# A change to a kernel

A Trainium2 kernel in raw Bass. Each change is traced through the code before it is run; then its result is given, and at the end why.

## The inputs

The reference program's inputs, by name, type and shape:

~~~text
x: float32 [1, 1024, 128]
ctx_1024: float32 [1, 6404, 128]
g_xattn: float32 [1]
g_ffn: float32 [1]
L0_xattn_Wq: float32 [128, 128]
L0_xattn_Wkv: float32 [16, 128]
L0_xattn_Wc: float32 [128, 128]
L0_ffn_rW1: float32 [128, 512]
L0_ffn_rb1: float32 [512]
L0_ffn_rW2: float32 [512, 512]
L0_ffn_rb2: float32 [512]
L0_ffn_rW3: float32 [512, 8]
L0_ffn_rb3: float32 [8]
L0_ffn_eW1: float32 [8, 128, 512]
L0_ffn_eb1: float32 [8, 512]
L0_ffn_eW2: float32 [8, 512, 128]
L0_ffn_eb2: float32 [8, 128]
~~~

## The kernel

This version passes the check below. Parts that the changes do not touch are left out, as marked.

~~~python
from contextlib import ExitStack
import concourse.bass as bass
from concourse import mybir
# ... lines 4 to 9 stand in the diff
AX = mybir.AxisListType
P = 128
D = 128
TOK = 1024
NT = TOK // P
M = 6404
# ... lines 16 to 19 left out
HALF = 512
NL = TOK // HALF
# ... lines 22 to 24 left out
KH = HID // P
E, TOPK = 8, 2
CAP = int(TOK / E * 1.25)
SLOTS = E * CAP
NS = SLOTS // P
SENT = 4
NG, GH = 4, 4
RS = 32
W = 256
NQ = TOK // W
TQ = W // P
HB = HALF // W
NCH = 8
CH_ENDS = [2 * -(-PAIRS * (c + 1) // (2 * NCH)) for c in range(NCH)]
CHUNKS = [(0 if c == 0 else CH_ENDS[c - 1], CH_ENDS[c]) for c in range(NCH)]
CHUNK = max(e - b for b, e in CHUNKS)
MID = CHUNKS[NCH // 2][0]
NKG = -(-PAIRS // HALF)
LOWEST = -3.0e38
SEARCHED = NT - 2
# ... lines 45 to 50 stand in the diff
    kv = ctx_mem.rearrange("a m d -> (a m) d")
    kv_pairs = ctx_mem.rearrange("a (r two) d -> (a r) (two d)", two=2)
    xf = x.rearrange("a l d -> (a l) d")
    outf = out.rearrange("a l d -> (a l) d")
    with ExitStack() as stack:
        def sb(name, shape, dt=F32):
            return stack.enter_context(nc.sbuf_tensor(name, shape, dt))
        def sem(name):
            return stack.enter_context(nc.semaphore(name))
        ps = stack.enter_context(nc.psum_tensor("ps", [P, 8 * HALF], F32))
        def bank(b, n=1):
            return ps[:, b * HALF:(b + n) * HALF]
        ident = sb("ident", [P, P])
        ones = sb("ones", [P, P])
        below = sb("below", [P, P])
        x_sb = sb("x_sb", [P, NT, D])
        consts = sb("consts", [P, HALF])
        C_WQ, C_WC, C_WKV, C_B, C_ROW = 0, 128, 256, 272, 320
# ... lines 69 to 80 left out
        iota8 = sb("iota8", [P, E])
# ... lines 82 to 88 left out
        rw3_sb = sb("rw3_sb", [P, KH, RS])
        fold = sb("fold", [P, E])
        with ExitStack() as found:
# ... lines 92 to 94 left out
            pick_s = found.enter_context(nc.sbuf_tensor("pick_s", [P, NT + 1, NEAR], F32R))
        ew1_sb = sb("ew1_sb", [P, E, HID])
        ew2_sb = sb("ew2_sb", [P, E, KH, D])
        iota1 = sb("iota1", [P, NEAR])
        thr = sb("thr", [P, NS])
# ... lines 100 to 130 left out
        at = sba("at", [P, 2], U32)
# ... lines 132 to 185 left out
        probs = [s[:, 0:GH * W].rearrange("p (j l) -> p j l", j=GH)
                 for s in (kv_flat, kv_flat[:, GH * W:], kv_flat[:, 20 * W:], id_row)]
        av = kv_flat[:, 8 * W:16 * W].rearrange("p (a g l) -> p a g l", a=2, g=NG)
        mem = kv_flat[:, 16 * W:16 * W + TOK].rearrange("p (t d) -> p t d", t=NT)
        memT = kv_flat[:, 16 * W + TOK:16 * W + 2 * TOK]
        k_dense = kv_flat[:, 0:TOK]
        kd_dense = kv_flat[:, TOK:TOK + HALF]
        memT_d = kv_flat[:, 16 * W + 2 * TOK:16 * W + 2 * TOK + HALF]
        rise = kv_flat[:, 8 * W:8 * W + 4 * HALF].rearrange("p (b k) -> p b k", b=4)
# ... lines 195 to 201 left out
        routed = sb("routed", [P, NS, D])
        dT = sb("dT", [P, SLOTS])
        hh = sb("hh", [P, 2, KH, CAP])
        eoT = sb("eoT", [P, SLOTS])
        with ExitStack() as hidden:
            h1_hi = hidden.enter_context(nc.sbuf_tensor("h1_hi", [P, KH, HALF], F32R))
# ... lines 208 to 230 stand in the diff
        tok1_i = sb("tok1_i", [P, TOK], mybir.dt.int32)
        tok1_row = sb("tok1_row", [P, TOK])
# ... lines 233 to 246 stand in the diff
        away = sb("away", [P, NS])
        away_f = sb("away_f", [P, NS])
        away_row = sb("away_row", [P, NS], U32)
        sent = sb("sent", [P, SENT, D])
        back = sb("back", [P, TOPK, NT, D])
        tok_row = sb("tok_row", [P, NS], U32)
        xn_rows = nc.dram_tensor("xn_rows", [TOK, D], F32)
        home = nc.dram_tensor("home", [TOPK * TOK + SENT * P, D], F32)
        eo = sb("eo", [P, NS, 2, D], F32R)
        acc = sb("acc", [P, NT, D])
        fin = sb("fin", [P, NT, D])
        router_parts = fin[:].rearrange("p t d -> p (t d)")
        s_x = [sem(f"x_loaded{half}") for half in range(NL)]; s_kv = [sem(f"kv_loaded{j}") for j in range(6)]
# ... lines 260 to 281 left out
        s_dve = sem("dve_step"); s_dveb = sem("dve_attention_step"); s_pool = sem("pool_step")
# ... lines 283 to 285 left out
        s_rz = sem("router_columns_zeroed"); s_rp = sem("router_chunk_products"); s_rps = sem("router_chunks_copied"); s_fold = sem("fold_ready")
        s_r = sem("router_logits"); s_m8 = sem("router_sorted"); s_e8 = sem("router_exp")
        s_mask = sem("mask_ready"); s_pos = sem("positions_ready"); s_tok = sem("token_numbers_ready")
        s_xst = sem("xn_rows_stored"); s_pb = sem("place_picks_ready"); s_iw = sem("info_weights_ready"); s_pw = sem("weight_picks_ready"); s_inw = sem("info_weights_product"); s_in = sem("info_product")
        s_tokr = sem("slot_rows_ready"); s_rt = [sem(f"routed{j}_gathered") for j in range(3)]
# ... lines 291 to 362 left out
        LOW_AT = {2: [0], 4: [1, 2], 6: [3]}
        SECOND_HALF = ((0, HI), (1, HI), (0, LO), (1, LO), (2, HI), (2, LO), (3, HI), (3, LO))
        def rows_at(s):
            return [(layer, k) for layer, k, part in HIDDEN_AT.get(s, ()) if part == LO]
        U0 = 6 * HALF + 400
# ... lines 368 to 373 stand in the diff
        def by_count(eng, emit):
            with eng.register("rows_" + str(eng.engine).split(".")[-1]) as reg:
                eng.wait_ge(s_count, 1)
                eng.reg_load(reg, n_rows[0:1, 0:1])
                n = eng.snap(reg, min_val=1, max_val=TOK)
# ... lines 379 to 386 left out
        def _(sp):
            for half in range(NL):
# ... lines 389 to 403 left out
            def minus_max_rows(T):
                for q, done in enumerate(max_turns(T)):
                    sp.wait_ge(s_p1u, done)
# ... lines 407 to 412 left out
                    if q == 0:
# ... lines 414 to 416 left out
                        sp.dma_start(rw3_sb[:, :, 0:E], rW3.rearrange("(k p) n -> p k n", p=P)).then_inc(s_w, 16)
# ... lines 418 to 439 left out
        def _(pool):
            n = [0]
            def link(ins):
                n[0] += 1
                ins.then_inc(s_pool, 1)
                pool.wait_ge(s_pool, n[0])
# ... lines 446 to 456 left out
            pool.memset(rw3_sb[:], 0.0).then_inc(s_rz, 1)
            pool.wait_ge(s_xn, NT // 2)
            for j in range(6):
                pool.wait_ge(s_kv[j], 16)
                r, tiles = (P, slice(j * KV_PIECE, (j + 1) * KV_PIECE)) if j < 5 else (TAIL, slice(NKV - 1, NKV))
                pool.tensor_tensor(kv_nat[0:r, tiles, 1, :], kv_nat[0:r, tiles, 1, :], kv_nat[0:r, tiles, 0, :],
                                   ALU.subtract).then_inc(s_kd, 1)
            link(pool.iota(iota8_i[:], pattern=[[1, E]], base=0, channel_multiplier=0))
            pool.tensor_copy(iota8[:], iota8_i[:]).then_inc(s_const, 1)
# ... lines 466 to 474 left out
            pool.tensor_scalar(first_row[:], rr[:], float(NCH), None, ALU.mult).then_inc(s_const, 1)
# ... lines 476 to 522 left out
            def index_of(i):
# ... lines 524 to 529 left out
                pool.tensor_scalar(diag[:], ident[:], idxf[:, i:i + 1], None, ALU.mult).then_inc(s_diag, 1)
# ... lines 531 to 571 left out
            def gather(T):
# ... lines 573 to 584 left out
                for k in range(KH + 1):
# ... lines 586 to 589 left out
                    pool.tensor_tensor(lo, raw, hi.bitcast(F32), ALU.subtract).then_inc(s_rws, 1)
                pool.wait_ge(s_rws, KH + 1)
            def gather_rows(T):
# ... lines 593 to 599 left out
                r = slice(3 * RS, 4 * RS)
# ... lines 601 to 608 left out
            by_count(pool, gather)
            for half in range(NL):
                pool.wait_ge(s_ve, NL + half + 1)
                t = slice(4 * half, 4 * half + 4)
                pool.tensor_tensor(rstd[:, t], var_eps[:, t], minus_half[:, t], ALU.pow).then_inc(s_rstd, 1)
# ... lines 614 to 626 stand in the diff
            pool.tensor_copy(tok1_row[:], tok1_i[:]).then_inc(s_tok, 1)
            pool.wait_ge(s_xst, 16 * NL)
            pool.wait_ge(s_tokr, 1)
            def send(t):
                pool.wait_ge(s_sent, t + 1)
# ... lines 632 to 634 left out
            for t in range(NS):
                if t >= 3:
                    pool.wait_ge(s_dT, t - 2)
                pool.indirect_dma_start(out=routed[:, t, :], out_offset=None, in_=xn_rows[:, :],
                                        in_offset=bass.IndirectOffsetOnAxis(ap=tok_row[:, t:t + 1], axis=0)
# ... lines 640 to 647 left out
        def _(act):
# ... lines 649 to 659 left out
            act.copy(consts[:, 0:D], ps[:, 3 * HALF:3 * HALF + D]).then_inc(s_cs, 1)
# ... lines 661 to 691 left out
            for i in range(NT):
# ... lines 693 to 713 left out
                if i == 0:
                    copy_q_nat(0)
                    act.wait_ge(s_cT, 2)
                    act.copy(consts[:, D:C_ROW + 10], ps[:, 7 * HALF + D:7 * HALF + C_ROW + 10]).then_inc(s_cs, 1)
                    act.wait_ge(s_cs, 2)
                    act.activation(gates[:], consts[:, C_ROW + E:C_ROW + E + 2], ACT.Tanh).then_inc(s_cs, 1)
# ... lines 720 to 741 left out
            def hidden_rows(layer, half, k):
                src, done, to, c = ((s_h1, s_h1s, h1_hi[:, k, :], C_B + E * KH) if layer == 1 else
# ... lines 744 to 746 left out
                act.activation(to, bank(n % 4), ACT.Relu, bias=consts[:, c + k:c + k + 1]).then_inc(done, 1)
# ... lines 748 to 752 left out
            def near_keys(T):
                block2, n = slice(2 * RS, 3 * RS), T * P
                act.wait_ge(s_cnt, 1)
                act.activation(copies, ps[:, CN:CN + NT].unsqueeze(2).broadcast_to([P, NT, P]), ACT.Identity,
                               bias=ones[:, 0:1]).then_inc(s_cp, 1)
# ... lines 758 to 806 left out
            def attention_act(T):
# ... lines 808 to 817 left out
                def copy_av(group):
# ... lines 819 to 822 left out
                    act.copy(av[:, q % 2, g, :], ps[:, 6 * HALF:6 * HALF + W]).then_inc(s_avc, 1)
                for period in range(1, NQ + 2):
                    for s in range(steps):
# ... lines 826 to 843 left out
                        if period == NQ + 1 and s == 0:
                            act.wait_ge(s_xT, NL + 1)
# ... lines 846 to 850 left out
            act.wait_ge(s_xT, NL + 2)
# ... lines 852 to 857 left out
            act.wait_ge(s_m8, NL)
# ... lines 859 to 865 left out
            for e in range(E + 2):
                for k in (range(KH) if e < E else ()):
# ... lines 868 to 871 left out
                    act.activation(hh[:, e % 2, k, :], ps[:, b * HALF:b * HALF + CAP], ACT.Relu,
                                   bias=consts[:, C_B + KH * e + k:C_B + KH * e + k + 1]).then_inc(s_e1s, 1)
                    if k == KH // 2 - 1 and e + 1 < E:
                        copy_routed(e + 1)
                if e >= 2 and e - 2 in groups:
                    act.wait_ge(s_iw, 1)
                    act.wait_ge(s_eT, groups.index(e - 2) + 1)
                    for n, t in enumerate(done_with[e - 2]):
                        row = ps[:, 6 * HALF + n * P:6 * HALF + (n + 1) * P]
                        if t < SENT:
                            act.activation(sent[:, t, :], row, ACT.Identity, scale=info[:, 1, t:t + 1]).then_inc(s_sent, 1)
                        else:
                            act.activation(eo[:, t, 0, :], row, ACT.Identity, scale=info[:, 1, t:t + 1]).then_inc(s_eh, 1)
        @block.vector
        def _(dve):
            n = [0]
            def link(ins):
                n[0] += 1
                ins.then_inc(s_dve, 1)
                dve.wait_ge(s_dve, n[0])
            def normalise(src, tiles, phase):
                dve.wait_ge(s_rstd, phase)
                for i in tiles:
                    dve.tensor_scalar(xn[:, i, :], src[:, i, :], mv[:, i, 0:1], rstd[:, i:i + 1],
                                      ALU.subtract, ALU.mult).then_inc(s_xn, 1)
            link(dve.memset(best[:], LOWEST))
            for half in range(NL):
                dve.wait_ge(s_x[half], 16)
                for i in range(4 * half, 4 * half + 4):
                    n[0] += 1
                    dve.bn_stats(stats[:, i, :], x_sb[:, i, :]).then_inc(s_dve, 1)
                dve.wait_ge(s_dve, n[0])
                for i in range(4 * half, 4 * half + 4):
                    n[0] += 1
                    dve.bn_aggr(mv[:, i, :], stats[:, i, :]).then_inc(s_dve, 1)
                dve.wait_ge(s_dve, n[0])
# ... lines 908 to 910 left out
            def kvt_lows(jobs):
                for k in jobs:
# ... lines 913 to 915 left out
                    dve.tensor_tensor(kvt_lo[part][:, cols], ps[:, (6 + part) * HALF:(6 + part) * HALF + cols.stop - cols.start],
                                      kvt_hi[part][:, cols], ALU.subtract).then_inc(s_klo, 1)
            def low_q(half):
                dve.wait_ge(s_qhi, half + 1)
                cols = slice(half * HALF, (half + 1) * HALF)
                dve.tensor_tensor(q_lo[:, cols], bank(q_bank[half]), q_hi[:, cols], ALU.subtract).then_inc(s_qlo, 1)
# ... lines 922 to 924 left out
            def dot_of(i):
                dve.wait_ge(s_dots, i + 1)
                dve.tensor_reduce(dot[:, i % 2:i % 2 + 1], apart_q[:], AX.X, ALU.add).then_inc(s_dot, 1)
# ... lines 928 to 935 left out
            def picks_of_tokens(t0, t1):
                for t in range(t0, t1):
                    dve.tensor_scalar(pick_s[:, t, :], iota1[:], slot[:, t:t + 1], None, ALU.is_equal).then_inc(s_pk, 1)
# ... lines 939 to 958 left out
            for i in range(NT):
                b2 = i % 2
                for c, (start, end) in enumerate(CHUNKS):
# ... lines 962 to 978 left out
                    if c == 3 and i >= SEARCHED:
                        dve.wait_ge(s_scu, m + 1)
                        link(dve.max(best8[:, b2, 0, :], best[:, b2, 1, :]))
                        dve.max_index(at8[:, b2, 0, :], best8[:, b2, 0, :], m_all[b2][:, 0:MID]).then_inc(s_idx, 1)
# ... lines 983 to 1002 left out
                else:
                    link(dve.max(best8[:, b2, 1, :], best[:, b2, 2, :]))
                    dve.max_index(at8[:, b2, 1, :], best8[:, b2, 1, :], m_all[b2][:, MID:PAIRS]).then_inc(s_idx, 1)
                    n[0] += 1
                    dve.tensor_tensor(later[:], best8[:, b2, 1, 0:1], best8[:, b2, 0, 0:1], ALU.is_gt).then_inc(s_dve, 1)
# ... lines 1008 to 1024 left out
            dve.tensor_scalar(diag[:], ident[:], idxf[:, i:i + 1], None, ALU.mult).then_inc(s_diag, 1)
# ... lines 1026 to 1040 left out
            dve.tensor_scalar(pick_s[:, i, :], iota1[:], slot[:, i:i + 1], None, ALU.is_equal).then_inc(s_dve, 1)
            picks_of_tokens(EARLY + 1, NT - 1)
            dve.wait_ge(s_dve, n[0])
# ... lines 1044 to 1046 left out
            def near_keys(T):
                n, hk = T * P, T * P // 2
                dve.wait_ge(s_mTs, T)
                dve.tensor_tensor(memT_d[:, 0:hk], memT[:, hk:n], memT[:, 0:hk], ALU.subtract).then_inc(s_md, 1)
# ... lines 1051 to 1055 left out
                dve.tensor_copy(k_blk[0:RS, 0, 0:n], k_dense[0:RS, 0:n]).then_inc(s_kb, 1)
# ... lines 1057 to 1064 left out
            def far_rows(link, n):
# ... lines 1066 to 1078 left out
                for i in range(NT):
                    dve.tensor_scalar(pick_p[:, i, :], iota1[:, 0:P], slot_p[:, i:i + 1], None, ALU.is_equal).then_inc(s_pk, 1)
# ... lines 1081 to 1088 left out
                dve.sem_inc(s_idxc, 1)
            def far_keys(link, n):
# ... lines 1091 to 1117 left out
                dve.tensor_tensor(v_ext[:, 0:T, 0:DH], ps[:, 4 * HALF:4 * HALF + T * DH].rearrange("p (t d) -> p t d", t=T),
                                  weight_v[:, 0:T].unsqueeze(2).broadcast_to([P, T, DH]), ALU.mult).then_inc(s_vx, 1)
# ... lines 1120 to 1127 left out
            def low_xn(half):
                dve.wait_ge(s_xTs, NL + half + 1)
                dve.tensor_tensor(xn_lo[:], bank(4 + half), xn_hi[:], ALU.subtract).then_inc(s_xl, 1)
            def low_rows(half, k):
                m, pair_of = KH * half + k, KH // 2 * half + k // 2 + 1
                dve.wait_ge(s_h1s, m + 1)
                if k % 2 == 0:
# ... lines 1135 to 1139 left out
                    dve.wait_ge(s_h1f, pair_of)
                else:
                    dve.wait_ge(s_h1fa, pair_of)
                dve.tensor_tensor(h1_lo[:, k, :], h1_f[:, k % 2, :], h1_hi[:, k, :].bitcast(F32), ALU.subtract
                                  ).then_inc(s_h1l, 1)
            def attention_dve(T):
                n = [0]
                def link(ins):
                    n[0] += 1
                    ins.then_inc(s_dveb, 1)
                    dve.wait_ge(s_dveb, n[0])
# ... lines 1151 to 1158 left out
                def near_values():
# ... lines 1160 to 1163 left out
                    dve.tensor_tensor(v_ext[:, 0:T, 0:DH], ps[:, U0 + 8:U0 + 8 + T * DH].rearrange("p (t d) -> p t d", t=T),
                                      weight_v[:, 0:T].unsqueeze(2).broadcast_to([P, T, DH]), ALU.mult).then_inc(s_vx, 1)
                def max_job(m):
# ... lines 1167 to 1178 left out
                    elif unit is not None:
# ... lines 1180 to 1182 left out
                        dve.tensor_reduce(to, sc, AX.X, ALU.max).then_inc(s_p1u, 1)
                    else:
# ... lines 1185 to 1187 left out
                        dve.scalar_tensor_tensor(out=nm_lo[:, c], in0=mt, scalar=-1.0, in1=nm_hi[:, c].bitcast(F32),
                                                 op0=ALU.mult, op1=ALU.subtract).then_inc(s_p1u, 1)
# ... lines 1190 to 1193 left out
                for period in range(1, NQ + 2):
                    for s in range(steps):
                        if period >= 2 and s >= 2 and s % 2 == 0 and (s - 2) // 4 < TQ:
                            i = TQ * (period - 2) + (s - 2) // 4
                            if (s - 2) % 4 == 0:
# ... lines 1199 to 1201 left out
                                dve.tensor_tensor(att[:].rearrange("p (h d) -> p h d", h=H), a[:, :, 0:DH],
                                                  rden[:].unsqueeze(2).broadcast_to([P, H, DH]), ALU.mult
# ... lines 1204 to 1215 left out
                        if period == NQ and s == 1:
                            normalise(x1, range(4), NL + 1)
# ... lines 1218 to 1223 left out
                            max_job(m)
            by_count(dve, attention_dve)
            normalise(x1, range(4, NT), NL + 2)
            low_xn(1)
            for k in range(KH):
# ... lines 1229 to 1298 stand in the diff
            link(dve.tensor_scalar(rs8[:], rs8[:], gates[:, 1:2], None, ALU.mult))
# ... lines 1300 to 1312 stand in the diff
            link(dve.tensor_copy(weight_b[:, 1], weight_r[:, 0]))
            link(dve.tensor_tensor(weight_r[:, 1], weight_r[:, 0], weight_b[:, 1], ALU.subtract))
            link(dve.tensor_copy(weight_b[:, 2], weight_r[:, 1]))
            for k in range(3):
                last = dve.tensor_tensor(pick_w[:, :, k, :], pick_a[:],
                                         weight_b[:, k, :].unsqueeze(2).broadcast_to([P, kt, NS]), ALU.mult)
            last = dve.tensor_copy(pick_w[:, NT:, 3, :], pick_a[:, NT:, :])
            last.then_inc(s_pw, 1)
            dve.wait_ge(s_inw, 1)
            link(dve.tensor_copy(info_w[:].rearrange("p k s -> p (k s)"), ps[:, 6 * HALF:6 * HALF + 4 * NS]))
            link(dve.tensor_tensor(info_s[:], info_w[:, 0, :], info_w[:, 1, :], ALU.add))
            link(dve.tensor_tensor(info[:, 1, :], info_s[:], info_w[:, 2, :], ALU.add))
            dve.sem_inc(s_iw, 1)
            some = slice(0, SENT)
            link(dve.tensor_scalar(away[:, some], info[:, 0, some], 0.0, None, ALU.is_equal))
            link(dve.scalar_tensor_tensor(out=away_f[:, some], in0=tok1[:, some], scalar=float(TOPK * TOK), in1=away[:, some],
                                          op0=ALU.add, op1=ALU.mult))
            link(dve.scalar_tensor_tensor(out=away[:, some], in0=info_w[:, 3, some], scalar=float(TOK), in1=away_f[:, some],
                                          op0=ALU.mult, op1=ALU.add))
            dve.scalar_tensor_tensor(out=away_row[:, some], in0=away[:, some], scalar=-1.0, in1=info[:, 0, some],
                                     op0=ALU.add, op1=ALU.add).then_inc(s_away, 1)
            dve.wait_ge(s_tok, 2)
            for e in range(E + 2):
                for t in (done_with[e] if e < E else ()):
                    if t < SENT:
                        continue
                    dve.tensor_scalar(get[:, t, :], tok1_row[:], info[:, 0, t:t + 1], None, ALU.is_equal)
# ... lines 1340 to 1344 left out
                if e >= 2 and e - 2 in groups and done_with[e - 2][-1] >= SENT:
                    rows_done = done_with[e - 2][-1] + 1 - SENT
                    dve.wait_ge(s_eh, rows_done)
                    for k, t in enumerate(done_with[e - 2]):
                        if t < SENT:
                            continue
                        dve.scalar_tensor_tensor(out=eo[:, t, 1, :], in0=ps[:, 6 * HALF + k * P:6 * HALF + (k + 1) * P],
                                                 scalar=info[:, 1, t:t + 1], in1=eo[:, t, 0, :].bitcast(F32),
                                                 op0=ALU.mult, op1=ALU.subtract).then_inc(s_eo, 1)
            for k in range(TOPK):
                dve.wait_ge(s_back[k], 16)
                for half in range(NL):
                    t = slice(4 * half, 4 * half + 4)
                    n[0] += 1
                    dve.tensor_tensor(x1[:, t], x1[:, t], back[:, k, t], ALU.add).then_inc(s_dve, 1)
                dve.wait_ge(s_dve, n[0])
# ... lines 1361 to 1374 left out
        def _(pe):
# ... lines 1376 to 1378 left out
            pe.transpose(ps[:, 3 * HALF + C_WQ:3 * HALF + C_WQ + D], wq_nat[:], ident[:]).then_inc(s_cT, 1)
# ... lines 1380 to 1429 left out
            def keep_clock(b, n, some):
                for _ in range(n):
                    pe.matmul(bank(b), some[:], some[:].unsqueeze(1).broadcast_to([P, 4, P]), start=True, stop=True)
            def index_row(i):
# ... lines 1434 to 1436 left out
                else:
                    pe.wait_ge(s_qn, NL)
                pe.matmul(ps[:, 6 * HALF:6 * HALF + P], ones[:], diag[:], start=True, stop=True).then_inc(s_row, 1)
# ... lines 1440 to 1454 left out
            for i in range(NT):
                q_h, q_l = q_hi[:, i * P:(i + 1) * P], q_lo[:, i * P:(i + 1) * P]
                for c, (start, end) in enumerate(CHUNKS):
# ... lines 1458 to 1468 left out
                    for part, done in ((1, s_scd), (0, s_sc)):
# ... lines 1470 to 1474 left out
                        pe.matmul(o, q_l, hi, start=False, stop=True).then_inc(done, 1)
# ... lines 1476 to 1493 left out
            def found_rows(i, last):
                pe.wait_ge(s_pk, i + 1)
                for k, half in enumerate((row_hi, row_lo)):
                    done = pe.matmul(bank(0), half[:, i, :], pick_s[:, NT if last else i, :], start=(i == 0 and k == 0),
                                     stop=(last and k == 1))
                return done
            def count_repeats(i):
                for t in range(i + 1):
                    last = pe.matmul(ps[:, CN + t:CN + t + 1], matches(i, t), all_b[:, 0:1], start=False, stop=(i == NT - 1),
                                     skip_group_check=True)
# ... lines 1504 to 1509 left out
            pe.matmul(ps[:, CN:CN + NT], all_b[:], seen_f[:, 0:1].broadcast_to([P, NT]), start=True, stop=False,
                      skip_group_check=True)
# ... lines 1512 to 1520 left out
            for i in range(EARLY, NT):
                pe.wait_ge(s_rlp, i - EARLY + 1)
                done = found_rows(i, i == NT - 1)
            done.then_inc(s_rows, 1)
# ... lines 1525 to 1585 left out
            def far_keys(T):
# ... lines 1587 to 1591 left out
                for t in range(T + 1):
                    if t < T:
# ... lines 1594 to 1596 left out
                        pe.transpose(ps[:, (t % 2) * HALF:(t % 2) * HALF + P], mem[:, t, :], ident[:]).then_inc(s_mT, 1)
# ... lines 1598 to 1624 left out
            def attention_pe(T):
# ... lines 1626 to 1629 left out
                def weigh(u):
# ... lines 1631 to 1636 left out
                    for j in range(GH):
                        last = pe.matmul(ps[RS * j:RS * (j + 1), 6 * HALF:6 * HALF + W], v_ext[:, t, :],
                                         probs[u % len(probs)][:, j, :], start=(t == 0), stop=(t == T - 1),
                                         skip_group_check=True)
                    last.then_inc(s_avd, 1)
                def max_job(m):
# ... lines 1643 to 1655 left out
                    if by_rise(T, m):
                        for b, keys, done in ((job_bank(T, m) + 1, kd_blk, s_p1d), (job_bank(T, m), k_blk, s_p1)):
                            o = ps[:, b * HALF:b * HALF + hu * hk].rearrange("p (j k) -> p j k", j=hu)
                            pe.matmul(o, q_rows[:, g, i * P:(i + 1) * P], keys[:, j0:j1, 0:hk], start=True, stop=True
                                      ).then_inc(done, 1)
# ... lines 1661 to 1668 left out
                def logits(u, take):
# ... lines 1670 to 1694 left out
                for period in range(1, NQ + 2):
                    for s in range(steps):
# ... lines 1697 to 1712 left out
                        if period == NQ + 1 and s == 0:
# ... lines 1714 to 1718 left out
                            pe.wait_ge(s_xTs, NL + 1)
                        if period >= 2 and s >= 1 and (s - 1) // 4 < TQ:
                            i = TQ * (period - 2) + (s - 1) // 4
                            part = (s - 1) % 4
                            if part == 0:
# ... lines 1724 to 1726 left out
                                for g in range(NG):
                                    last = pe.transpose(ps[:, b7 + g * P:b7 + (g + 1) * P],
                                                        av[:, period % 2, g, (i % TQ) * P:(i % TQ + 1) * P], ident[:])
                                last.then_inc(s_avT, 1)
                            elif part == 1:
                                pe.wait_ge(s_att, i + 1)
                                pe.transpose(ps[:, b7:b7 + P], att[:], ident[:]).then_inc(s_attT, 1)
                            elif part == 2:
                                pe.wait_ge(s_attTs, i + 1)
                                pe.matmul(ps[:, b7:b7 + D], attT[:], consts[:, C_WC:C_WC + D], start=True, stop=True
# ... lines 1737 to 1741 left out
            hidden_products(2, 0, 3, HI)
            turn_xn(1)
            hidden_products(2, 0, 3, LO)
            pe.wait_ge(s_xTs, NL + 2)
            for k, part in SECOND_HALF:
# ... lines 1747 to 1797 stand in the diff
                    if before[0] == "turn":
                        pe.wait_ge(s_dTs, before[1] + 1)
                    else:
                        pe.wait_ge(s_e1s, KH * before[1] + before[2] + 1)
            def turn_routed(e):
                for t in turned_for[e]:
# ... lines 1804 to 1806 left out
                    pe.transpose(ps[:, b:b + P], routed[:, t, :], ident[:]).then_inc(s_dT, 1)
            turn_routed(0)
            rows_done = 0
            for e in range(E + 3):
                if e == 1:
                    pe.wait_ge(s_pw, 1)
                    for i in range(TOPK * NT):
                        last = pe.matmul(ps[:, 6 * HALF:6 * HALF + 4 * NS], pick_b[:, i, :],
                                         pick_w[:, i].rearrange("p k s -> p (k s)"), start=(i == 0), stop=(i == TOPK * NT - 1))
                    last.then_inc(s_inw, 1)
                for k in range(KH):
                    if e < E:
# ... lines 1819 to 1821 left out
                        pe.matmul(ps[:, b * HALF:b * HALF + CAP], ew1_sb[:, e, k * P:(k + 1) * P],
                                  dT[:, e * CAP:(e + 1) * CAP], start=True, stop=True).then_inc(s_e1, 1)
# ... lines 1824 to 1873 left out
~~~

## The check

Each version is built for the chip and then run in the instruction-level simulator with its race detector on. The run must end, and the outputs must be finite and agree with the reference within bounds. A version can fail by a data race, a semaphore race, a deadlock, NaN or inf, wrong values, a read of memory that it has not written, or a refusal by the build. The simulator fills memory that was never written with NaN and refuses most reads of bytes that still belong to an earlier tile. The race detector takes semaphore waits and drains, with what follows from them, as order. Queue order serves between TensorE's matmuls and transposes, except in the row-tile case below; on another engine it does not order a compute instruction's write after an earlier compute instruction's read, whatever the distance. It also counts as data races, when nothing orders them, two engines on one PSUM bank and 32-partition quadrant, reads included; two matmuls from different row tiles of one tiling mode into one bank and quadrant; and two Pool instructions in which different Q7 cores both read or both write the same 16 partitions, the cores being counted from each operand's start partition. A wait on an engine's compute instruction covers its earlier compute instructions. Most reads of SBUF or PSUM bytes last written under another tensor's name are refused, padding included.

## Change 1, to the kernel above

~~~diff
--- before.py
+++ after.py
@@ -4,6 +4,7 @@
 F32 = mybir.dt.float32
 F32R = mybir.dt.float32r
 BF16 = mybir.dt.bfloat16
+F16 = mybir.dt.float16
 U32 = mybir.dt.uint32
 ALU = mybir.AluOpType
 ACT = mybir.ActivationFunctionType
@@ -45,6 +46,7 @@
 STEP = CHUNKS[1][1] - CHUNKS[1][0]
 LEAD = 5
 FAR = 16384.0
+WHOLE = 8388608.0
 NEAR = 4 * P
 EARLY = NT - 3
 def program(nc, x, ctx_mem, g_xattn, g_ffn, Wq, Wkv, Wc, rW1, rb1, rW2, rb2, rW3, rb3, eW1, eb1, eW2, eb2, out):
@@ -208,23 +210,27 @@
             h1_lo = hidden.enter_context(nc.sbuf_tensor("h1_lo", [P, KH, HALF], F32R))
             h2 = hidden.enter_context(nc.sbuf_tensor("h2", [P, KH, TOK], F32))
         get = sb("get", [P, NS, TOK], F32R)
-        r8 = sb("r8", [P, NT, E])
         m8 = sb("m8", [P, NT, 8])
         i8 = sb("i8", [P, NT, 8], U32)
-        i8f = sb("i8f", [P, TOPK, NT])
+        i8c = sb("i8c", [P, TOPK, NT])
         e8 = sb("e8", [P, NT, 8])
         below_top = sb("below_top", [P, NT, 8])
         sum8 = sb("sum8", [P, NT])
         rs8 = sb("rs8", [P, NT])
-        pick = sb("pick", [P, TOPK, NT, E])
-        counts = [sb(f"counts{k}", [P, 4 + NT, E]) for k in range(4)]
+        pick = sb("pick", [P, TOPK, NT, E], BF16)
+        pairs8 = sb("pairs8", [P, NT // NL, E])
+        taken = sb("taken", [P, E], BF16)
+        below_r = sb("below_r", [P, P], BF16)
+        all_r = sb("all_r", [P, P], BF16)
+        bias_e = sb("bias_e", [P, E])
+        bias_col = sb("bias_col", [P, 1])
         scr = sb("scr", [P, TOPK, NT, E])
         place = sb("place", [P, TOPK * NT])
         keep = sb("keep", [P, TOPK * NT])
         dest = sb("dest", [P, TOPK * NT])
         slot1 = sb("slot1", [P, TOPK * NT])
-        above_s = sb("above_s", [P, TOPK * NT, NS])
-        slot_a = sb("slot_a", [P, TOPK * NT])
+        slot_w = sb("slot_w", [P, TOPK * NT])
+        slot_d = sb("slot_d", [P, TOPK * NT])
         slot_b = sb("slot_b", [P, TOPK * NT])
         tmpw = sb("tmpw", [P, TOPK, NT])
         weight = sb("weight", [P, TOPK * NT])
@@ -233,14 +239,13 @@
         tok1_i8 = sb("tok1_i8", [P, NT], mybir.dt.int32)
         tok1 = sb("tok1", [P, NT])
         pick_a = sb("pick_a", [P, TOPK * NT, NS], BF16)
-        pick_id = sb("pick_id", [P, TOPK * NT, 2, NS], BF16)
+        pick_id = sb("pick_id", [P, TOPK * NT, NS], F16)
         pick_w = sb("pick_w", [P, TOPK * NT, 4, NS], BF16)
         pick_b = sb("pick_b", [P, TOPK * NT, P], BF16)
         weight_b = sb("weight_b", [P, 3, TOPK * NT], BF16)
         weight_r = sb("weight_r", [P, 2, TOPK * NT])
-        tile_of = sb("tile_of", [P, TOPK * NT])
-        iota1_b = sb("iota1_b", [P, P], BF16)
-        info_id = sb("info_id", [P, 2, NS])
+        iota_c = sb("iota_c", [P, P], BF16)
+        iota_w = sb("iota_w", [P, NS])
         info = sb("info", [P, 2, NS])
         info_w = sb("info_w", [P, 4, NS])
         info_s = sb("info_s", [P, NS])
@@ -368,6 +373,9 @@
         SL = 5 * HALF
         SPARE = HALF - 8
         CN = 4 * HALF
+        def router_logits(i):
+            o = (6 if i < 4 else 7 if i < 6 else 3) * HALF + (i % 4) * E
+            return ps[:, o:o + E]
         def matches(i, t):
             at = (i * (i + 1) // 2 + t) * P
             return same[:, at:at + P]
@@ -614,13 +622,11 @@
             pool.wait_ge(s_x1, NT)
             link(pool.iota(tok1_i8[:], pattern=[[P, NT]], base=1, channel_multiplier=1))
             link(pool.tensor_copy(tok1[:], tok1_i8[:]))
-            for k in range(4):
-                link(pool.memset(counts[k][:], 0.0))
+            link(pool.memset(all_r[:], 1.0))
+            link(pool.tensor_copy(below_r[:], below[:]))
             link(pool.memset(pick_w[:, :, 3, :], 0.0))
-            for k in range(TOPK):
-                link(pool.tensor_scalar(tile_of[:, k * NT:(k + 1) * NT], tok1[:], tok1[:, 0:1], 1.0 / P,
-                                        ALU.subtract, ALU.mult))
-            link(pool.tensor_copy(iota1_b[:], iota1[:, 0:P]))
+            link(pool.tensor_scalar(iota_w[:], iota1[:, 0:NS], WHOLE, None, ALU.add))
+            link(pool.tensor_scalar(iota_c[:], iota1[:, 0:P], -(P + 1) / 2, None, ALU.add))
             pool.sem_inc(s_tok, 1)
             pool.memset(back[:], 0.0).then_inc(s_zero, 1)
             link(pool.iota(tok1_i[:], pattern=[[1, TOK]], base=1, channel_multiplier=0))
@@ -1229,70 +1235,79 @@
                 low_rows(1, k)
             dve.tensor_reduce(fold[:], ident[:].rearrange("p (c r) -> p r c", c=KH)[:, 0:E, :], AX.X, ALU.add
                               ).then_inc(s_fold, 1)
+            link(dve.tensor_tensor(bias_e[:], ident[:, 0:E], consts[:, C_ROW:C_ROW + E], ALU.mult))
+            link(dve.tensor_reduce(bias_col[:], bias_e[:], AX.X, ALU.add))
             def picks_of(half):
                 t, th = slice(4 * half, 4 * half + 4), NT // NL
-                dve.wait_ge(s_rp, half + 1)
                 for k in range(HB):
-                    dve.tensor_copy(router_parts[:, half * HALF + k * W:half * HALF + (k + 1) * W],
-                                    ps[:, (4 + half) * HALF + k * W:(4 + half) * HALF + (k + 1) * W]).then_inc(s_rps, 1)
-                dve.wait_ge(s_r, 4 * half + 4)
-                logits = ps[:, (6 + half) * HALF:(6 + half) * HALF + 4 * E].rearrange("p (t e) -> p t e", t=4)
-                link(dve.tensor_tensor(r8[:, t, :], logits,
-                                       consts[:, C_ROW:C_ROW + E].unsqueeze(1).broadcast_to([P, 4, E]), ALU.add))
-                for i in range(4 * half, 4 * half + 4):
-                    n[0] += 1
-                    dve.max(m8[:, i, :], r8[:, i, :]).then_inc(s_dve, 1)
+                    dve.wait_ge(s_rp, half * (k + 1) + 1)
+                    b = (5, 2)[k] if half else 4
+                    dve.tensor_scalar(router_parts[:, half * HALF + k * W:half * HALF + (k + 1) * W],
+                                      ps[:, b * HALF + k * W:b * HALF + (k + 1) * W], bias_col[:, 0:1], None, ALU.add
+                                      ).then_inc(s_rps, 1)
+                for c in range(2):
+                    pair_of = range(4 * half + 2 * c, 4 * half + 2 * c + 2)
+                    for i in pair_of:
+                        n[0] += 1
+                        dve.wait_ge(s_r, i + 1 if half else 4)
+                        dve.max(m8[:, i, :], router_logits(i)).then_inc(s_dve, 1)
+                    dve.wait_ge(s_dve, n[0])
+                    for i in pair_of:
+                        n[0] += 1
+                        dve.max_index(i8[:, i, :], m8[:, i, :], router_logits(i)).then_inc(s_dve, 1)
                 dve.wait_ge(s_dve, n[0])
+                dve.wait_ge(s_tok, 1)
+                chosen_e = i8[:, t, 0:TOPK].rearrange("p t k -> p k t")
+                dve.tensor_tensor(pick[:, :, t], iota8[:].unsqueeze(1).unsqueeze(1).broadcast_to([P, TOPK, th, E]),
+                                  chosen_e.unsqueeze(3).broadcast_to([P, TOPK, th, E]), ALU.is_equal).then_inc(s_mask, 1)
                 dve.tensor_tensor(below_top[:, t, :], m8[:, t, :], m8[:, t, 0:1].broadcast_to([P, 4, 8]), ALU.subtract
                                   ).then_inc(s_m8, 1)
-                for i in range(4 * half, 4 * half + 4):
-                    n[0] += 1
-                    dve.max_index(i8[:, i, :], m8[:, i, :], r8[:, i, :]).then_inc(s_dve, 1)
-                dve.wait_ge(s_dve, n[0])
-                link(dve.tensor_copy(i8f[:, :, t], i8[:, t, 0:TOPK].rearrange("p t k -> p k t")))
-                link(dve.tensor_tensor(pick[:, :, t], iota8[:].unsqueeze(1).unsqueeze(1).broadcast_to([P, TOPK, th, E]),
-                                       i8f[:, :, t].unsqueeze(3).broadcast_to([P, TOPK, th, E]), ALU.is_equal))
-                dve.wait_ge(s_tok, 1)
-                at = 4 + 4 * half
-                link(dve.tensor_tensor(counts[0][:, at:at + th, :], pick[:, 0, t], pick[:, 1, t], ALU.add))
-                for k in range(3):
-                    link(dve.tensor_tensor(counts[k + 1][:, at:at + th, :], counts[k][:, at:at + th, :],
-                                           counts[k][:, at - 2 ** k:at - 2 ** k + th, :], ALU.add))
-                dve.sem_inc(s_mask, 1)
+                link(dve.tensor_scalar(i8c[:, :, t], chosen_e, float(CAP), (P + 1) / 2, ALU.mult, ALU.add))
+                if half == 0:
+                    dve.wait_ge(s_mask, 1)
+                    link(dve.tensor_tensor(pairs8[:], pick[:, 0, t], pick[:, 1, t], ALU.add))
+                    link(dve.tensor_reduce(taken[:], pairs8[:].rearrange("p t e -> p e t"), AX.X, ALU.add))
             def slots_of(half):
                 t, th = slice(4 * half, 4 * half + 4), NT // NL
                 of = lambda a: a[:].rearrange("p (k t) -> p k t", k=TOPK)[:, :, t]
                 dve.wait_ge(s_pos, half + 1)
                 pos = ps[:, (4 + 3 * half) * HALF + P:(4 + 3 * half) * HALF + P + th * E].rearrange("p (t e) -> p t e", t=th)
+                dve.wait_ge(s_mask, half + 1)
                 link(dve.tensor_tensor(scr[:, :, t], pick[:, :, t], pos.unsqueeze(1).broadcast_to([P, TOPK, th, E]), ALU.mult))
                 link(dve.tensor_reduce(of(place), scr[:, :, t], AX.X, ALU.add))
-                n[0] += 1
-                dve.tensor_scalar(of(keep), of(place), float(CAP), None, ALU.is_lt).then_inc(s_dve, 1)
-                link(dve.scalar_tensor_tensor(out=of(dest), in0=i8f[:, :, t], scalar=float(CAP), in1=of(place),
-                                              op0=ALU.mult, op1=ALU.add))
-                link(dve.scalar_tensor_tensor(out=of(slot1), in0=of(dest), scalar=1.0, in1=of(keep),
-                                              op0=ALU.add, op1=ALU.mult))
+                link(dve.tensor_tensor(of(dest), of(place), i8c[:, :, t], ALU.add))
+                link(dve.scalar_tensor_tensor(out=of(slot1), in0=of(place), scalar=float(CAP), in1=of(dest),
+                                              op0=ALU.is_lt, op1=ALU.mult))
+                link(dve.tensor_scalar(of(slot_w), of(slot1), 1.0 / P, WHOLE, ALU.mult, ALU.add))
                 by_slot = lambda a: a.rearrange("p (k t) s -> p k t s", k=TOPK)[:, :, t]
                 every = lambda a: a.unsqueeze(1).unsqueeze(1).broadcast_to([P, TOPK, th, NS])
                 each = lambda a: of(a).unsqueeze(3).broadcast_to([P, TOPK, th, NS])
-                link(dve.tensor_tensor(by_slot(above_s[:]), every(thr[:]), each(slot1), ALU.is_lt))
-                link(dve.tensor_reduce(of(slot_a), by_slot(above_s[:]), AX.X, ALU.add))
                 n[0] += 1
-                dve.tensor_tensor(by_slot(pick_a[:]), every(iota1[:, 0:NS]), each(slot_a), ALU.is_equal).then_inc(s_dve, 1)
-                link(dve.scalar_tensor_tensor(out=of(slot_b), in0=of(slot_a), scalar=-float(P), in1=of(slot1),
-                                              op0=ALU.mult, op1=ALU.add))
+                dve.tensor_scalar(of(slot_d), of(slot_w), -WHOLE, -float(P), ALU.add, ALU.mult).then_inc(s_dve, 1)
                 n[0] += 1
-                dve.tensor_scalar(of(slot_b), of(slot_b), float(P), None, ALU.add).then_inc(s_dve, 1)
-                dve.tensor_scalar(by_slot(pick_id[:, :, 0, :]), by_slot(pick_a[:]), tok1[:, 0:1], None, ALU.mult)
-                dve.tensor_tensor(by_slot(pick_id[:, :, 1, :]), by_slot(pick_a[:]), each(tile_of), ALU.mult)
+                dve.tensor_tensor(by_slot(pick_a[:]), every(iota_w[:]), each(slot_w), ALU.is_equal).then_inc(s_dve, 1)
+                dve.wait_ge(s_dve, n[0] - 1)
+                n[0] += 1
+                dve.tensor_tensor(of(slot_b), of(slot_d), of(slot1), ALU.add).then_inc(s_dve, 1)
+                dve.wait_ge(s_dve, n[0] - 1)
+                dve.tensor_tensor(by_slot(pick_id[:]), by_slot(pick_a[:]),
+                                  tok1[:, t].unsqueeze(1).unsqueeze(3).broadcast_to([P, TOPK, th, NS]), ALU.mult)
                 dve.wait_ge(s_dve, n[0])
                 for k in range(TOPK):
                     for i in range(k * NT + 4 * half, k * NT + 4 * half + th):
-                        dve.tensor_scalar(pick_b[:, i, :], iota1_b[:], slot_b[:, i:i + 1], None, ALU.is_equal
+                        dve.tensor_scalar(pick_b[:, i, :], iota_c[:], slot_b[:, i:i + 1], None, ALU.is_equal
                                           ).then_inc(s_pb, 1)
+                n[0] += 1
+                dve.tensor_scalar(of(keep), of(place), float(CAP), None, ALU.is_lt).then_inc(s_dve, 1)
             picks_of(0)
             slots_of(0)
             picks_of(1)
+            slots_of(1)
+            kt = TOPK * NT
+            dve.wait_ge(s_in, NL)
+            dve.tensor_scalar(tok_row[:], ps[:, 6 * HALF + P:6 * HALF + P + NS], -1.0, 0.0, ALU.add, ALU.max).then_inc(s_tokr, 1)
+            n[0] += 1
+            dve.tensor_copy(info[:, 0, :], ps[:, 6 * HALF + P:6 * HALF + P + NS]).then_inc(s_dve, 1)
             dve.wait_ge(s_e8, 1)
             link(dve.tensor_reduce(sum8[:], e8[:], AX.X, ALU.add))
             link(dve.reciprocal(rs8[:], sum8[:]))
@@ -1300,13 +1315,7 @@
             for k in range(TOPK):
                 n[0] += 1
                 dve.tensor_tensor(tmpw[:, k, :], e8[:, :, k], rs8[:], ALU.mult).then_inc(s_dve, 1)
-            slots_of(1)
-            kt = TOPK * NT
-            dve.wait_ge(s_in, NL)
-            link(dve.tensor_copy(info_id[:].rearrange("p k s -> p (k s)"), ps[:, 6 * HALF + P:6 * HALF + P + 2 * NS]))
-            link(dve.scalar_tensor_tensor(out=info[:, 0, :], in0=info_id[:, 1, :], scalar=float(P), in1=info_id[:, 0, :],
-                                          op0=ALU.mult, op1=ALU.add))
-            dve.tensor_scalar(tok_row[:], info[:, 0, :], -1.0, 0.0, ALU.add, ALU.max).then_inc(s_tokr, 1)
+            dve.wait_ge(s_dve, n[0])
             link(dve.tensor_tensor(weight[:], tmpw[:].rearrange("p k t -> p (k t)"), keep[:], ALU.mult))
             link(dve.tensor_copy(weight_b[:, 0], weight[:]))
             link(dve.tensor_tensor(weight_r[:, 0], weight[:], weight_b[:, 0], ALU.subtract))
@@ -1747,51 +1756,59 @@
                 hidden_products(1, 1, k, part)
             def router_chunks(half):
                 pe.wait_ge(s_h2s, KH * (half + 1))
-                for c in range(KH):
-                    last = pe.matmul(ps[RS * c:RS * (c + 1), (4 + half) * HALF:(5 + half) * HALF], rw3_sb[:, c, :],
-                                     h2[:, c, half * HALF:(half + 1) * HALF], start=True, stop=True,
-                                     skip_group_check=True)
-                last.then_inc(s_rp, 1)
-            def router_logits(half):
+                for b, c0, c1 in (((5, 0, W), (2, W, HALF)) if half else ((4, 0, HALF),)):
+                    for c in range(KH):
+                        last = pe.matmul(ps[RS * c:RS * (c + 1), b * HALF + c0:b * HALF + c1], rw3_sb[:, c, :],
+                                         h2[:, c, half * HALF + c0:half * HALF + c1], start=True, stop=True,
+                                         skip_group_check=True)
+                    last.then_inc(s_rp, 1)
+            def fold_logits(half):
                 pe.wait_ge(s_fold, 1)
                 for i in range(4 * half, 4 * half + 4):
                     if i % 2 == 0:
                         pe.wait_ge(s_rps, i // 2 + 1)
-                    o = (6 + half) * HALF + (i % 4) * E
-                    pe.matmul(ps[:, o:o + E], router_parts[:, i * P:(i + 1) * P], fold[:], start=True, stop=True
+                    pe.matmul(router_logits(i), router_parts[:, i * P:(i + 1) * P], fold[:], start=True, stop=True
                               ).then_inc(s_r, 1)
             router_chunks(0)
             def token_places(half):
                 pe.wait_ge(s_mask, half + 1)
-                th, at = NT // NL, 4 + 4 * half
-                o = ps[:, (4 + 3 * half) * HALF + P:(4 + 3 * half) * HALF + P + th * E]
-                pe.matmul(o, below[:], counts[0][:, at:at + th, :].rearrange("p t e -> p (t e)"), start=True, stop=False)
-                pe.matmul(o, ones[:], counts[3][:, at - 1:at - 1 + th, :].rearrange("p t e -> p (t e)"), start=False,
-                          stop=True).then_inc(s_pos, 1)
+                pe.wait_ge(s_tok, 1)
+                th, o = NT // NL, (4 + 3 * half) * HALF + P
+                for k in range(TOPK):
+                    pe.matmul(ps[:, o:o + th * E], below_r[:], pick[:, k, 4 * half:4 * half + th].rearrange("p t e -> p (t e)"),
+                              start=(k == 0), stop=False, skip_group_check=True)
+                if half:
+                    pe.matmul(ps[:, o:o + th * E].rearrange("p (t e) -> p t e", t=th), all_r[:],
+                              taken[:].unsqueeze(1).broadcast_to([P, th, E]), start=False, stop=False, skip_group_check=True)
+                for j in range(th - 1):
+                    for k in range(TOPK):
+                        last = pe.matmul(ps[:, o + (j + 1) * E:o + th * E].rearrange("p (t e) -> p t e", e=E), all_r[:],
+                                         pick[:, k, 4 * half + j].unsqueeze(1).broadcast_to([P, th - 1 - j, E]), start=False,
+                                         stop=(j == th - 2 and k == TOPK - 1), skip_group_check=True)
+                last.then_inc(s_pos, 1)
             def slot_rows(half):
                 done, th = TOPK * NT // NL * half, NT // NL
                 for k in range(TOPK):
                     for i in range(k * NT + 4 * half, k * NT + 4 * half + th):
                         done += 1
                         pe.wait_ge(s_pb, done)
-                        last = pe.matmul(ps[:, 6 * HALF + P:6 * HALF + P + 2 * NS], pick_b[:, i, :],
-                                         pick_id[:, i].rearrange("p k s -> p (k s)"), start=(done == 1),
-                                         stop=(done == TOPK * NT))
+                        last = pe.matmul(ps[:, 6 * HALF + P:6 * HALF + P + NS], pick_b[:, i, :], pick_id[:, i],
+                                         start=(done == 1), stop=(done == TOPK * NT))
                 last.then_inc(s_in, 1)
             for step, (k, part) in enumerate(SECOND_HALF):
                 hidden_products(2, 1, k, part)
                 if step == 2:
-                    router_logits(0)
+                    fold_logits(0)
                 if step == 5:
                     token_places(0)
             router_chunks(1)
-            router_logits(1)
+            fold_logits(1)
             slot_rows(0)
-            keep_clock(0, 10, iota1_b)
+            keep_clock(0, 5, iota_c)
             token_places(1)
-            keep_clock(0, 9, iota1_b)
+            keep_clock(0, 6, iota_c)
             slot_rows(1)
-            keep_clock(0, 15, iota1_b)
+            keep_clock(0, 15, iota_c)
             def slot_free(item):
                 if item >= 2:
                     before = ITEMS[item - 2]
~~~

### Trace

1. Hunks in order.
   - `F16` and `WHOLE` are added.
   - `r8`, `i8f`, `counts`, `above_s`, `slot_a`, `tile_of`, `iota1_b` and `info_id` go. `i8c`, `pairs8`, `taken`, `below_r`, `all_r`, `bias_e`, `bias_col`, `slot_w`, `slot_d`, `iota_c` and `iota_w` arrive. `pick` becomes BF16, and `pick_id` becomes F16 with one plane.
   - `router_logits(i)` places logits in bank 6 (i 0 to 3), bank 7 (i 4, 5) and bank 3 (i 6, 7).
   - Pool fills the new constants before `s_tok` 1.
   - DVE `picks_of` and `slots_of` are rewritten, and `tok_row` moves up.
   - PE splits router chunk 1 over banks 5 and 2, folds per tile, and counts places with `pick`, `taken`, `below_r` and `all_r`. `keep_clock` counts change.

2. Pool constants. Does every new name have a writer before its reader? `all_r`, `below_r`, `iota_w` and `iota_c` are each written through `link` before `pool.sem_inc(s_tok, 1)`. DVE waits `s_tok` 1 inside `picks_of(0)`, and `slots_of` follows. PE waits `s_tok` 1 in `token_places(0)`, which stands before the first `keep_clock(0, 5, iota_c)`. `pick_w` plane 3 is still zeroed. These are ordered.

3. Slot arithmetic. The printed code does not show how `iota1` is filled, but the old `slot_a` use fits a start at 1. `i8c` = 160e + 64.5, so `slot1` = s + 64.5 for kept tokens and 0 for dropped ones.
   - Division by 128 is exact, and adding 2^23 rounds to a whole number. s=0 gives 0.504, so 1. s=127 gives 1.496, so 1. s=128 gives 1.504, so 2. s=1279 gives 10.496, so 10. No ties occur.
   - `iota_w` holds 2^23+1 to 2^23+10, all exact in fp32.
   - `slot_d` = -128(tile+1), so `slot_b` = (s mod 128) - 63.5. `iota_c` runs from -63.5 to 63.5 in halves, at most 7 significant bits, exact in bf16.
   - A dropped token has `slot_b` 0, which no half value equals, and `slot_w` = 2^23, which matches no column.
   - Token numbers up to 1024 are exact in fp16.

   The values hold.

4. Orders inside `slots_of`. `slot_d` is increment n-1 and `pick_a` is n. `wait_ge(s_dve, n[0] - 1)` before `slot_b` covers `slot_d`. After `slot_b` the counter has grown by one, so the next n-1 wait covers `pick_a` before `pick_id` reads it. The full wait covers `slot_b` before the `pick_b` loop. `keep` is last and unwaited there. Its reader `weight` follows `dve.wait_ge(s_dve, n[0])` after `tmpw`. No gap shows.

5. Places. For tile j of a half, the `below_r` products add earlier partitions of the same tile. The product for source j goes to tiles j+1 to 3. Half 1 also adds the partition sum of `taken`, which totals half 0. Starts: k=0 covers all 32 columns with `start=True`, and the rest accumulate. `taken` is at most 4, exact in bf16. It is linked before `picks_of(1)` raises `s_mask` to 2, which PE awaits.

6. `tensor_reduce(taken[:], ..., ALU.add)` has a BF16 output. Whether the builder refuses a bf16 sum here, or a lifting scope stands in the omitted lines, cannot be read. The Trainium skill does not say. The same holds for a BF16 stationary operand against an F16 moving one in `slot_rows`. Both remain risks, neither is established.

7. Bias. `bias_e` = ident[:, 0:8] times the bias row, so partition r below 8 gets bias r and the others get 0. Added once to the 128 partial rows before `fold`, it appears once per expert. Each `link` orders the next step.

8. Router chunks. `s_rp` receives 1 in half 0 and 2 in half 1, 3 in total. DVE waits `half * (k + 1) + 1`: 1, 1, then 2, 3. In half 1 the k=0 read is bank 5 while PE may write bank 2, so the banks differ. k=1 reads bank 2 columns 256 to 511 after `s_rp` 3, and those are the columns PE wrote. `s_rps` reaches 2, then 4.

9. Logits in half 0. `dve.wait_ge(s_r, i + 1 if half else 4)` gives 4 for every i, so all four bank 6 matmuls have ended before `dve.max` reads. Clean.

10. Logits in half 1. Does the same hold per pair? PE: i=4 waits `s_rps` 3, writes `ps[:, 3584:3592]` in bank 7 and raises `s_r` to 5. i=5 has no wait (`i % 2` is 1). It writes `ps[:, 3592:3600]`, also bank 7, and raises `s_r` to 6.
    - DVE: pair (4, 5), i=4: `wait_ge(s_r, 5)`, then `dve.max(m8[:, 4, :], router_logits(4))` reads bank 7. Only the next trip waits for 6.
    - So what orders matmul 5 against max 4? DVE knows only `s_r` 5, which covers matmul 4 and earlier. PE's last knowledge of DVE is `s_rps` 3, raised before max 4. PE's next wait, `s_rps` 4, is for i=6, and that too is raised before the max loop.
    - Neither direction has an edge. Both cover 128 partitions, hence all four quadrants of bank 7.
    - Disjoint columns do not help. The Trainium skill's PSUM page states that a TensorE write and a VectorE read on one bank and quadrant collide even at disjoint columns, and asks for guarding by bank. The check counts this pair as a data race.

11. The second pair repeats it: max 6 waits `s_r` 7 and reads bank 3 while matmul 7 writes bank 3 columns 24 to 31 with no wait. The `max_index` reads come after a `s_dve` wait covering max 5, which waited for `s_r` 6, so those are ordered against matmul 5.

12. Remaining places. `token_places(1)` writes bank 7 after `s_mask` 2, past the logit reads of that bank. `tok_row` and `info` read bank 6 after `s_in` 2. The following PE writes to bank 6 are `pick_b` by `pick_w` after `s_pw`, a later DVE signal. No second fault appears.

13. Weighing. The arithmetic and most hand-offs hold. The unordered pair of step 10 exists on every schedule, since it depends on missing edges and not on timing. A builder refusal over the bf16 sum would come sooner, but the printed lines do not establish it. The forecast is a data race on PSUM bank 7 between PE's logit matmul for tile 5 and DVE's `max` for tile 4.

Verdict before the run: it fails with a data race (chance of passing: 10 in 100).

### Result

The version was refused by the build.

~~~text
ValueError: Not accumulating in float32! This might be a precision bug. Fix or silence `with nc.allow_low_precision(reason=...):`
  line 1888, in kernel: program(nc, *args)
  line 891, in program: @block.vector
  line 1302, in _: picks_of(0)
  line 1269, in picks_of: link(dve.tensor_reduce(taken[:], pairs8[:].rearrange("p t e -> p e t"), AX.X, ALU.add))
~~~

## Trying a fix

Step 6 left this refusal open: line 1269 adds into `taken`, BF16, without a float32 accumulator. The repair sums into `taken_f` in float32, then copies the exact counts, at most 4. The patch also closes step 10's bank race: each `max` now waits for its pair's logits.

~~~diff
--- before.py
+++ after.py
@@ -220,4 +220,5 @@
         pick = sb("pick", [P, TOPK, NT, E], BF16)
         pairs8 = sb("pairs8", [P, NT // NL, E])
+        taken_f = sb("taken_f", [P, E])
         taken = sb("taken", [P, E], BF16)
         below_r = sb("below_r", [P, P], BF16)
@@ -1250,5 +1251,5 @@
                     for i in pair_of:
                         n[0] += 1
-                        dve.wait_ge(s_r, i + 1 if half else 4)
+                        dve.wait_ge(s_r, pair_of.stop if half else 4)
                         dve.max(m8[:, i, :], router_logits(i)).then_inc(s_dve, 1)
                     dve.wait_ge(s_dve, n[0])
@@ -1267,5 +1268,6 @@
                     dve.wait_ge(s_mask, 1)
                     link(dve.tensor_tensor(pairs8[:], pick[:, 0, t], pick[:, 1, t], ALU.add))
-                    link(dve.tensor_reduce(taken[:], pairs8[:].rearrange("p t e -> p e t"), AX.X, ALU.add))
+                    link(dve.tensor_reduce(taken_f[:], pairs8[:].rearrange("p t e -> p e t"), AX.X, ALU.add))
+                    link(dve.tensor_copy(taken[:], taken_f[:]))
             def slots_of(half):
                 t, th = slice(4 * half, 4 * half + 4), NT // NL
~~~

The sum lands in float32 and the linked copy finishes before `picks_of(1)` raises `s_mask` to 2. `pair_of.stop` is 6, then 8, so both writes to bank 7 or bank 3 precede its reads, and PE needs nothing from those `max` steps. `taken_f` costs 32 bytes, less than the removed tensors freed. The F16 against BF16 product and unseen lines remain risks; a pass is more likely than not. Chance of passing: 72 in 100.

The patched version passed the check.

The run confirms that the build accepts the float32 sum with the copy, and the F16 by BF16 product; it was not run on a chip. The patch cures the refusal. "without a float32 accumulator" is loose: VectorE computes in fp32 internally, and only the BF16 output changed. The wait hunk, not tested alone, gives up the overlap of matmul 5 with max 4 and of matmul 7 with max 6.

## Why change 1 failed

The build refuses an additive `tensor_reduce` whose output is narrower than float32 unless the kernel silences that rule. The rule concerns the form: four tiles with entries of 0 or 1 give a sum exact in bf16 either way. Before the change, the counts were F32 tiles added with `tensor_tensor`, and the one `tensor_reduce` it removed, into `slot_a`, wrote F32.

No run showed the race of step 10. Its rule is that a PSUM bank and quadrant needs an order between the two engines, even at disjoint columns.

On a chip. The build refuses this version, so no program exists and nothing reaches a chip.

The trace in hindsight. Step 6 quoted the right instruction and its BF16 output, then left it as a risk that "cannot be read". Step 13 ranked it below the race, although a build refusal comes before any simulation. The printed code gave something to lean on: the removed reduction wrote the fp32 tile `slot_a`, and this one has a BF16 destination with no printed `allow_low_precision` around it. The other risk of step 6, a BF16 stationary operand against an F16 moving one, did not come true.

The race of steps 10 and 11 was never run. By the printed lines it is likely real. The patched version does not have it, since its waits are 6 for the first pair and 8 for the second.

Step 12 named the `pick_b` by `pick_w` product as PE's following write to bank 6. It skipped `turn_routed(0)`, whose bank `b` is in left-out lines, so that closure was not established.

To carry over. When a change narrows tiles to bf16, check the output dtype of each additive `tensor_reduce` against the builder's float32 rule, even where the sums are small exact integers. Rank such a refusal ahead of any race, since it is met first.
